# A change to a kernel

A Trainium2 kernel in Tile for eight cores. Each change is traced through the code before it is run; then its result is given, and at the end why.

## The inputs

From the reference program:

~~~python
kernel_name = 'mk_prb_d1_jaxref_r8_0e0523'
~~~

The reference program's inputs, by name, type and shape, before any split over the cores:

~~~text
L0_attn_x: bfloat16 [32, 256, 128]
L0_attn_Wq: bfloat16 [128, 128]
L0_attn_bq: bfloat16 [128]
L0_attn_Wk: bfloat16 [128, 128]
L0_attn_bk: bfloat16 [128]
L0_attn_Wv: bfloat16 [128, 128]
L0_attn_bv: bfloat16 [128]
L0_attn_Wl: bfloat16 [128, 128]
L0_attn_bl: bfloat16 [128]
L0_attn_Wo: bfloat16 [128, 128]
L0_attn_bo: bfloat16 [128]
L0_ffn_gate_w: bfloat16 [128, 8]
L0_ffn_gate_b: bfloat16 [8]
L0_ffn_w1: bfloat16 [8, 128, 512]
L0_ffn_b1: bfloat16 [8, 512]
L0_ffn_w2: bfloat16 [8, 512, 128]
L0_ffn_b2: bfloat16 [8, 128]
L0_ffn_ln_g: bfloat16 [128]
L0_ffn_ln_b: bfloat16 [128]
~~~

## The kernel

This version passes the check below.

~~~python
import numpy as np
import concourse.bass as bass
from concourse import mybir
from concourse.libnrt import PhysicalAddress, get_dma_mask_from_physical, logical_to_physical_core_id
dt = mybir.dt
AF = mybir.ActivationFunctionType
ALU = mybir.AluOpType
AX = mybir.AxisListType
BF, F32, I32 = dt.bfloat16, dt.float32, dt.int32
SHARD = ("core_a", "core_b", "hbm")
NT = 8
NB = 4
NS = 23
CSH = 40.0
def input_shard_spec():
    return {"L0_attn_x": (SHARD, None, None)}
def bc(ap, axis, shape):
    return ap.unsqueeze(axis).to_broadcast(shape)
def kernel(tc, ins, outs):
    nc = tc.nc
    out = outs[0][:, :, :]
    g = {k.replace("L0_attn_", "").replace("L0_ffn_", ""): v[tuple(slice(None) for _ in v.shape)] for k, v in ins.items()}
    from contextlib import ExitStack
    with ExitStack() as es:
        sp = es.enter_context(tc.sbuf_pool(name="sb", bufs=1))
        rot = es.enter_context(tc.sbuf_pool(name="rot", bufs=3))
        wtp = es.enter_context(tc.sbuf_pool(name="wtp", bufs=14))
        htp = es.enter_context(tc.sbuf_pool(name="htp", bufs=4))
        ps_s = es.enter_context(tc.psum_pool(name="ps_s", bufs=2))
        ps_al = es.enter_context(tc.psum_pool(name="ps_al", bufs=1))
        ps_g = es.enter_context(tc.psum_pool(name="ps_g", bufs=1))
        ps_y = es.enter_context(tc.psum_pool(name="ps_y", bufs=1))
        dp = es.enter_context(tc.tile_pool(name="dp", bufs=1, space=bass.MemoryType.DRAM))
        def T(shape, dtype=F32, name=None):
            return sp.tile(shape, dtype, name=name)
        nc.scalar.preload_act_table_set("natural_log_exp_and_others")
        x_sb = T([128, NT, 128], BF, "x_sb")
        xv = g["x"].rearrange("b (p h) d -> p b h d", h=2)
        x4 = x_sb[:].rearrange("p (b h) d -> p b h d", h=2)
        wk = T([128, 128], BF, "wk"); wl = T([128, 128], BF, "wl"); wq = T([128, 128], BF, "wq")
        wv = T([128, 128], BF, "wv"); wo = T([128, 128], BF, "wo"); gw = T([128, 8], BF, "gw")
        bcol = T([128, 3], BF, "bcol")
        w1 = T([128, 8, 512], BF, "w1"); w1r = T([128, 8, 512], BF, "w1r"); wb = T([128, 8, 1152], BF, "wb")
        gbb = T([128, 8], BF, "gbb")
        crow = T([1, 3, 128], BF, "crow")
        xs = dp.tile([NT * 128, 128], BF, name="xs")
        nc.sync.dma_start(out=x4[:, 0:1], in_=xv[:, 0:1])
        nc.sync.dma_start(out=wk[:], in_=g["Wk"])
        nc.sync.dma_start(out=wl[:], in_=g["Wl"])
        nc.sync.dma_start(out=wq[:], in_=g["Wq"])
        nc.sync.dma_start(out=bcol[:, 0:1], in_=g["bq"].unsqueeze(1))
        nc.sync.dma_start(out=x4[:, 1:4], in_=xv[:, 1:4])
        nc.sync.dma_start(out=wv[:], in_=g["Wv"])
        nc.sync.dma_start(out=gw[:], in_=g["gate_w"])
        nc.sync.dma_start(out=gbb[:], in_=g["gate_b"].partition_broadcast(128))
        nc.gpsimd.memset(w1r[96:128], 0.0)
        nc.sync.dma_start(out=w1[0:127], in_=g["w1"][:, 0:127, :].rearrange("e d f -> d e f"))
        nc.sync.dma_start(out=w1[127:128], in_=g["b1"].unsqueeze(0))
        nc.sync.dma_start(out=w1r[0:127], in_=g["w1"][:, 127, :].partition_broadcast(127))
        nc.sync.dma_start(out=wo[:], in_=g["Wo"])
        nc.sync.dma_start(out=bcol[:, 1:2], in_=g["bv"].unsqueeze(1))
        nc.sync.dma_start(out=bcol[:, 2:3], in_=g["bl"].unsqueeze(1))
        for i, n in enumerate(("bo", "ln_b", "ln_g")):
            nc.sync.dma_start(out=crow[:, i, :], in_=g[n].unsqueeze(0))
        def load_w2():
            nc.gpsimd.memset(wb[:, :, 1024:1152], 0.0)
            nc.sync.dma_start(out=wb[0:1, :, 1024:1152], in_=g["b2"].unsqueeze(0))
            for e in range(8):
                nc.sync.dma_start(out=wb[:, e, 512:1024].rearrange("p (c d) -> p c d", d=128),
                                  in_=g["w2"][e].rearrange("(c f) d -> f c d", f=128))
        def load_wt():
            _, vs = nc.values_load_multi_w_load_instructions(eid_i[0:1, 0:NS], engines=[mybir.EngineType.SP], min_val=0, max_val=7)
            for i in range(NS):
                wt[i] = wtp.tile([128, 1152], BF, name="wt", tag="wt")
                nc.sync.dma_start(out=wt[i][:], in_=wbf[:, bass.ds(vs[i] * 1152, 1152)])
        F16 = dt.float16
        ident = T([128, 128], BF, "ident"); utri = T([128, 128], BF, "utri"); ones = T([128, 128], BF, "ones")
        iop = T([128, 128], F32, "iop")
        pcol = T([128, 1], I32, "pcol"); pc2 = T([128, 1], I32, "pc2"); pc2f = T([128, 1], F32, "pc2f")
        iota8 = T([128, 8], F32, "iota8"); msk = T([128, 4], F32, "msk"); mskb = T([128, 4], BF, "mskb")
        tok16 = T([128, 16], F16, "tok16")
        iolane = T([128, 128, 16], F16, "iolane")
        tri8 = T([8, 2, 8], F32, "tri8"); tri = T([8, 9, 8], BF, "tri")
        iotaC = T([8, 8], F32, "iotaC"); iot23 = T([1, NS], F32, "iot23")
        iot_t = T([128, 1024], F16, "iot_t")
        epsc = T([128, 1], F32, "epsc"); cshc = T([128, 1], F32, "cshc")
        imp = dict(allow_small_or_imprecise_dtypes=True)
        nc.gpsimd.iota(iop[:], [[1, 128]], base=0, channel_multiplier=-1, **imp)
        nc.gpsimd.iota(pcol[:], [[0, 1]], base=0, channel_multiplier=1)
        nc.gpsimd.iota(iota8[:], [[1, 8]], base=0, channel_multiplier=0, **imp)
        nc.gpsimd.iota(tri8[:], [[0, 2], [1, 8]], base=0, channel_multiplier=-1, **imp)
        nc.gpsimd.iota(iotaC[:], [[128, 8]], base=0, channel_multiplier=0, **imp)
        nc.gpsimd.iota(iot23[:], [[1, NS]], base=0, channel_multiplier=0, **imp)
        nc.gpsimd.iota(tok16[:], [[0, 2], [128, NT]], base=0, channel_multiplier=1, **imp)
        nc.gpsimd.iota(iolane[:], [[1, 128], [0, 16]], base=0, channel_multiplier=0, **imp)
        nc.vector.memset(ones[:], 1.0)
        nc.vector.memset(epsc[:], 1e-5)
        nc.vector.memset(cshc[:], -CSH)
        nc.vector.tensor_scalar(ident[:], iop[:], 0.0, None, op0=ALU.is_equal)
        nc.vector.tensor_scalar(utri[:], iop[:], 0.0, None, op0=ALU.is_gt)
        nc.vector.tensor_scalar(pc2[:], pcol[:], 3, 3, op0=ALU.logical_shift_right, op1=ALU.bitwise_and)
        nc.vector.tensor_copy(pc2f[:], pc2[:])
        nc.vector.tensor_scalar(msk[:], iota8[:, 0:4], pc2f[:], None, op0=ALU.is_equal)
        nc.vector.tensor_scalar(mskb[:], iota8[:, 0:4], pc2f[:], None, op0=ALU.is_equal)
        for t in range(NT):
            nc.vector.tensor_scalar(tri[:, t, :], tri8[:, 0, :], 0.0, 128.0, op0=ALU.is_gt, op1=ALU.mult)
        nc.vector.tensor_scalar(tri[:, 8, :], tri8[:, 0, :], 0.0, None, op0=ALU.is_ge)
        st = T([128, NT, 6], F32, "st"); mv = T([128, NT, 2], F32, "mv")
        lnv = T([128, NT], F32, "lnv"); rstd = T([128, NT], F32, "rstd")
        xn = T([128, NT, 128], BF, "xn")
        xnT = T([128, NT * 128], BF, "xnT")
        xT = T([128, NT * 128], BF, "xT")
        def stats(t0, t1):
            for t in range(t0, t1):
                nc.vector.bn_stats(st[:, t, :], x_sb[:, t, :])
            for t in range(t0, t1):
                nc.vector.bn_aggr(mv[:, t, :], st[:, t, :])
        def ln_rstd(t0, t1):
            nc.scalar.activation(lnv[:, t0:t1], mv[:, t0:t1, 1], AF.Ln, bias=epsc[:])
            nc.scalar.activation(rstd[:, t0:t1], lnv[:, t0:t1], AF.Exp, scale=-0.5)
        def ln_x(eng, t0, t1):
            for t in range(t0, t1):
                eng.tensor_scalar(xn[:, t, :], x_sb[:, t, :], mv[:, t, 0:1], rstd[:, t:t + 1],
                                  op0=ALU.subtract, op1=ALU.mult)
        def ln_t(t0, t1):
            p = ps_y.tile([128, t1 - t0, 128], BF, name="ptr", tag="y0")
            for t in range(t0, t1):
                nc.tensor.transpose(p[:, t - t0, :], xn[:, t, :], ident[:])
            nc.vector.tensor_copy(xnT[:, t0 * 128:t1 * 128], p[:].rearrange("p a b -> p (a b)"))
        wT = T([128, 2, 128], BF, "wT")
        wkl = T([128, 2, 128], BF, "wkl")
        bqc = T([128, 1], F32, "bqc")
        bvb = T([128, 128], BF, "bvb")
        def wprep():
            p = ps_g.tile([128, 2, 128], BF, name="pw", tag="g")
            nc.tensor.transpose(p[:, 0, :], wk[:], ident[:])
            nc.scalar.copy(wT[:, 0, :], p[:, 0, :])
            nc.vector.tensor_copy(bqc[:], bcol[:, 0:1])
            p2 = ps_al.tile([128, 256], F32, name="pw2", tag="al")
            nc.tensor.matmul(p2[:, 0:128], lhsT=wT[:, 0, :], rhs=wl[:], start=True, stop=True)
            nc.scalar.copy(wkl[:, 0, :], p2[:, 0:128])
        def wprep_v():
            p = ps_g.tile([128, 2, 128], BF, name="pwv", tag="g")
            nc.tensor.transpose(p[:, 1, :], wv[:], ident[:])
            nc.vector.tensor_copy(wT[:, 1, :], p[:, 1, :])
            p2 = ps_al.tile([128, 256], F32, name="pwv2", tag="al")
            nc.tensor.matmul(p2[:, 128:256], lhsT=wT[:, 1, :], rhs=wl[:], start=True, stop=True)
            nc.vector.tensor_copy(wkl[:, 1, :], p2[:, 128:256])
        qT = T([128, NT * 128], BF, "qT")
        kT = T([128, NT * 128], BF, "kT")
        kz = T([128, 4, NT * 128], BF, "kz")
        vx = T([128, NT, 16, 9], BF, "vx")
        nc.gpsimd.memset(vx[:, :, :, 8:9], 1.0)
        def proj_qk(b):
            s, e = b * 256, b * 256 + 256
            p = ps_y.tile([128, 512], F32, name="pk", tag="y1")
            p2 = p
            if b == 0:
                p2 = ps_y.tile([128, 512], F32, name="pq", tag="y0")
            nc.tensor.matmul(p[:, 0:256], lhsT=wkl[:, 0, :], rhs=xnT[:, s:e], start=True, stop=True)
            nc.tensor.matmul(p2[:, 256:512], lhsT=wq[:], rhs=xnT[:, s:e], start=True, stop=True)
            if b == 0:
                nc.scalar.activation(qT[:, s:e], p2[:, 256:512], AF.Identity, bias=bqc[:])
                nc.vector.tensor_scalar(kz[:, 0, s:e], p[:, 0:256], msk[:, 0:1], None, op0=ALU.mult)
                nc.scalar.copy(kT[:, s:e], p[:, 0:256])
                for i in range(1, 4):
                    nc.vector.tensor_scalar(kz[:, i, s:e], kT[:, s:e], msk[:, i:i + 1], None, op0=ALU.mult)
            else:
                nc.vector.tensor_copy(kT[:, s:e], p[:, 0:256])
                nc.vector.tensor_scalar(qT[:, s:e], p[:, 256:512], bqc[:], None, op0=ALU.add)
                nd = 2 if b == 1 else 4
                for i in range(nd):
                    nc.vector.tensor_scalar(kz[:, i, s:e], kT[:, s:e], msk[:, i:i + 1], None, op0=ALU.mult)
                for i in range(nd, 4):
                    nc.gpsimd.tensor_tensor(kz[:, i, s:e], kT[:, s:e], mskb[:, i:i + 1].to_broadcast([128, 256]), op=ALU.mult)
        def proj_v(b):
            pv = ps_y.tile([128, 512], F32, name="pv", tag="y1")
            for h in range(2):
                t = 2 * b + h
                nc.tensor.matmul(pv[:, h * 128:h * 128 + 128], lhsT=xnT[:, t * 128:t * 128 + 128],
                                 rhs=wkl[:, 1, :], start=True, stop=True)
            nc.vector.tensor_copy(vx[:, 2 * b:2 * b + 2, :, 0:8].rearrange("p t h d -> p (t h) d"),
                                  pv[:, 0:256].rearrange("p (a d) -> p a d", d=8))
        attnT = T([128, NB, 256], BF, "attnT")
        scale = 1.0 / np.sqrt(8.0)
        def qk(b, u):
            jp, i = u // 4, u % 4
            s_ps = ps_s.tile([128, 2, 512], F32, name="s_ps", tag="s")
            for kb in range(2):
                for jj in range(2):
                    j = 2 * jp + jj
                    nc.tensor.matmul(s_ps[:, jj, kb * 256:kb * 256 + 256],
                                     lhsT=kz[32 * j:32 * j + 32, i, b * 256 + kb * 128:b * 256 + kb * 128 + 128],
                                     rhs=qT[32 * j:32 * j + 32, b * 256:b * 256 + 256], start=True, stop=True)
            P = rot.tile([128, 2, 512], BF, name="P", tag="P")
            nc.scalar.activation(P[:].rearrange("p a b -> p (a b)"), s_ps[:].rearrange("p a b -> p (a b)"),
                                 AF.Exp, scale=scale, bias=cshc[:])
            return P
        def av(b, u, P, o_ps):
            jp, i = u // 4, u % 4
            for jj in range(2):
                h = 4 * (2 * jp + jj) + i
                for qh in range(2):
                    for kb in range(2):
                        nc.tensor.matmul(o_ps[:, qh, h, :], lhsT=P[:, jj, kb * 256 + qh * 128:kb * 256 + qh * 128 + 128],
                                         rhs=vx[:, 2 * b + kb, h, :], start=(kb == 0), stop=(kb == 1))
        o_sb = T([128, NB, 2, 128], BF, "o_sb")
        def norm(b, o_ps):
            r = rot.tile([128, 2, 16], F32, name="rcp", tag="rcp")
            nc.vector.reciprocal(r[:], o_ps[:, :, :, 8])
            nc.vector.tensor_tensor(o_sb[:, b].rearrange("p t (h d) -> p (t h) d", d=8),
                                    o_ps[:, :, :, 0:8].rearrange("p t h d -> p (t h) d"),
                                    bc(r[:].rearrange("p t h -> p (t h)"), 2, [128, 32, 8]), op=ALU.mult)
        def norm_t(b):
            pt = ps_g.tile([128, 2, 128], BF, name="pot", tag="g")
            for h in range(2):
                nc.tensor.transpose(pt[:, h, :], o_sb[:, b, h, :], ident[:])
            nc.vector.tensor_copy(attnT[:, b, :], pt[:].rearrange("p a b -> p (a b)"))
        class Attn:
            def __init__(self, b, u):
                self.b, self.u = b, u
            def produce(self):
                self.P = qk(self.b, self.u)
            def consume(self):
                if self.u == 0:
                    als[self.b] = ps_al.tile([128, 2, 16, 9], F32, name="al", tag="al")
                av(self.b, self.u, self.P, als[self.b])
                if self.u == 7:
                    norm(self.b, als[self.b])
        als = {}
        eid_i = T([1, NS], I32, "eid_i")
        prob = T([128, 2, NT], F16, "prob")
        stok = T([128, NS], F32, "stok"); sprob = T([128, NS], F32, "sprob"); stok_i = T([128, NS], I32, "stok_i")
        xsl = T([128, NS, 128], BF, "xsl")
        S3 = [128, NT, 8]
        S4 = [128, 2, NT, 8]
        R = {}
        gwf = T([128, 8], F32, "gwf"); gw2 = T([128, 2, 8], BF, "gw2")
        def gate_w():
            pcs = ps_g.tile([128, 8], F32, name="pcs", tag="g")
            nc.tensor.matmul(pcs[:], lhsT=ones[:], rhs=gw[:], start=True, stop=True)
            nc.vector.scalar_tensor_tensor(gwf[:], pcs[:], -1.0 / 128, gw[:], op0=ALU.mult, op1=ALU.add)
            nc.vector.tensor_copy(gw2[:, 0, :], gwf[:])
            nc.vector.tensor_tensor(gw2[:, 1, :], gwf[:], gw2[:, 0, :], op=ALU.subtract)
        def xt_t():
            p = ps_y.tile([128, NT, 128], BF, name="ptr2", tag="y0")
            for t in range(NT):
                nc.tensor.transpose(p[:, t, :], x_sb[:, t, :], ident[:])
            nc.vector.tensor_copy(xT[:], p[:].rearrange("p a b -> p (a b)"))
        def route_gate():
            pg = R["pg"] = ps_y.tile([128, 512], F32, name="pg", tag="y1")
            for t in range(NT):
                for k in range(2):
                    nc.tensor.matmul(pg[:, t * 8:t * 8 + 8], lhsT=xT[:, t * 128:t * 128 + 128], rhs=gw2[:, k, :],
                                     start=(k == 0), stop=(k == 1))
        lg3 = T(S3, F32, "lg3"); lg4 = T(S3, F32, "lg4")
        mx = T(S3, F32, "mx"); mi = T(S3, dt.uint32, "mi"); mif = T([128, 2, NT], F32, "mif")
        oh = T(S4, F32, "oh"); cum = T(S3, BF, "cum"); dv = T([128, NT], F32, "dv"); ex = T([128, NT], F32, "ex")
        ex1 = T([128, NT], F32, "ex1"); pr0 = T([128, NT], F32, "pr0")
        def route_top():
            nc.vector.tensor_tensor(lg3[:], R["pg"][:, 0:64].rearrange("p (t e) -> p t e", e=8), bc(rstd[:], 2, S3), op=ALU.mult)
            nc.vector.tensor_tensor(lg4[:], lg3[:], bc(gbb[:], 1, S3), op=ALU.add)
            for t in range(NT):
                nc.vector.max(mx[:, t, :], lg4[:, t, :])
            for t in range(NT):
                nc.vector.max_index(mi[:, t, :], mx[:, t, :], lg4[:, t, :])
            nc.vector.tensor_tensor(dv[:], mx[:, :, 1], mx[:, :, 0], op=ALU.subtract)
            nc.vector.tensor_copy(mif[:], mi[:].rearrange("p t k -> p k t")[:, 0:2, :])
            nc.vector.tensor_tensor(oh[:].rearrange("p k t e -> p (k t) e"),
                                    bc(mif[:].rearrange("p k t -> p (k t)"), 2, [128, 16, 8]),
                                    bc(iota8[:], 1, [128, 16, 8]), op=ALU.is_equal)
            nc.vector.tensor_tensor(cum[:], oh[:, 0], oh[:, 1], op=ALU.add)
            nc.scalar.activation(ex[:], dv[:], AF.Exp, scale=1.0 / 0.9)
        ccm = T([8, 8], F32, "ccm"); ct = T([8, 1], F32, "ct"); ctb = T([8, 128], BF, "ctb"); po = T(S4, F32, "po")
        sl_i = T([128, 16], I32, "sl_i"); lt = T([128, 2, 16], I32, "lt"); ltf = T([128, 2, 16], F16, "ltf")
        ohl = T([128, 128, 16], F16, "ohl"); oht = T([128, NS, 16], F16, "oht"); rr = T([128, 2, NS, 16], F16, "rr")
        ee = T([1, NS, 8], F32, "ee"); ef = T([1, NS], F32, "ef")
        def route_count():
            c2 = cum[:].rearrange("p t e -> p (t e)")
            pc = R["pc"] = ps_g.tile([128, 512], F32, name="pcnt", tag="g")
            for t in range(NT):
                nc.tensor.matmul(pc[0:8, 128:129], lhsT=cum[:, t, :], rhs=ones[:, 0:1], start=(t == 0), stop=(t == NT - 1))
            nc.vector.tensor_scalar(ccm[:], iotaC[:], pc[0:8, 128:129], None, op0=ALU.is_lt, op1=ALU.add, accum_out=ct[:])
            nc.vector.tensor_scalar(ctb[:], ones[0:8, :], ct[:], None, op0=ALU.mult)
        def route_pos():
            c2 = cum[:].rearrange("p t e -> p (t e)")
            pc = R["pp"] = ps_y.tile([128, 512], F32, name="pcnt2", tag="y0")
            nc.tensor.matmul(pc[:, 0:64], lhsT=utri[:], rhs=c2, start=True, stop=False)
            for t in range(1, NT):
                nc.tensor.matmul(pc[:, 8 * t:64], lhsT=ones[:], rhs=c2[:, 0:64 - 8 * t], start=False, stop=False)
            nc.tensor.matmul(pc[:, 0:64], lhsT=ctb[:], rhs=tri[:, 0:8, :].rearrange("p a b -> p (a b)"), start=False, stop=True)
            nc.tensor.matmul(pc[:, 64:72], lhsT=ctb[:], rhs=tri[:, 8, :], start=True, stop=True)
        def route_slot():
            pc = R["pp"]
            nc.vector.tensor_tensor(po[:], oh[:], bc(pc[:, 0:64].rearrange("p (t e) -> p t e", e=8), 1, S4), op=ALU.mult)
            with nc.allow_low_precision(reason="integers below 4096"):
                nc.vector.tensor_reduce(sl_i[:], po[:].rearrange("p k t e -> p (k t) e"), AX.X, ALU.add)
            nc.vector.tensor_tensor(ee[:], bc(iot23[:], 2, [1, NS, 8]), bc(pc[0:1, 64:72], 1, [1, NS, 8]), op=ALU.is_ge)
            nc.vector.tensor_scalar(lt[:, 0, :], sl_i[:], 127, None, op0=ALU.bitwise_and)
            nc.vector.tensor_scalar(lt[:, 1, :], sl_i[:], 7, None, op0=ALU.logical_shift_right)
            nc.vector.tensor_reduce(ef[:], ee[:], AX.X, ALU.add)
            nc.vector.tensor_copy(ltf[:], lt[:])
            nc.vector.tensor_scalar(ex1[:], ex[:], 1.0, None, op0=ALU.add)
            nc.vector.tensor_tensor(oht[:], iolane[:, 0:NS, :], bc(ltf[:, 1, :], 1, [128, NS, 16]), op=ALU.is_equal)
            nc.vector.reciprocal(pr0[:], ex1[:])
            nc.vector.tensor_scalar(eid_i[:], ef[:], 7.0, None, op0=ALU.min)
            nc.vector.tensor_tensor(rr[:, 0], oht[:], bc(tok16[:], 1, [128, NS, 16]), op=ALU.mult)
            nc.vector.tensor_copy(prob[:, 0, :], pr0[:])
            nc.vector.tensor_tensor(prob[:, 1, :], pr0[:], ex[:], op=ALU.mult)
            nc.vector.tensor_tensor(ohl[:], iolane[:], bc(ltf[:, 0, :], 1, [128, 128, 16]), op=ALU.is_equal)
            nc.vector.tensor_tensor(rr[:, 1], oht[:], bc(prob[:].rearrange("p k t -> p (k t)"), 1, [128, NS, 16]), op=ALU.mult)
        def route_list():
            pz = R["pz"] = ps_y.tile([128, 2, NS], F32, name="pz", tag="y0")
            for kt in range(16):
                nc.tensor.matmul(pz[:].rearrange("p a n -> p (a n)"), lhsT=ohl[:, :, kt],
                                 rhs=rr[:, :, :, kt].rearrange("p a n -> p (a n)"), start=(kt == 0), stop=(kt == 15))
            nc.vector.tensor_copy(stok_i[:], pz[:, 0, :])
            for i in range(NS):
                nc.gpsimd.indirect_dma_start(xsl[:, i, :], None, xs[:], bass.IndirectOffsetOnAxis(stok_i[:, i:i + 1], 0))
        def route_fin():
            nc.vector.tensor_copy(stok[:], R["pz"][:, 0, :])
            nc.vector.tensor_copy(sprob[:], R["pz"][:, 1, :])
        WB = 1152
        wt = {}
        wbf = wb[:].rearrange("p e f -> p (e f)")
        xgT = T([128, NS, 128], BF, "xgT")
        hTs = {}
        ye = T([128, NS, 128], BF, "ye")
        def w1prep(a, z):
            for e in range(a, z):
                nc.vector.tensor_tensor(wb[:, e, 0:512], w1[:, e, :], w1r[:, e, :], op=ALU.subtract)
        def gather(a, z):
            p = ps_g.tile([128, 4, 128], BF, name="pxg", tag="g")
            for i in range(a, z):
                nc.tensor.transpose(p[:, i - a, :], xsl[:, i, :], ident[:])
            nc.vector.tensor_copy(xgT[0:127, a:z, :], p[0:127, 0:z - a, :])
        class Ffn:
            def __init__(self, a, z):
                self.a, self.z = a, z
            def produce(self):
                a, z = self.a, self.z
                h_ps = ps_s.tile([128, 2, 512], F32, name="h_ps", tag="s")
                for i in range(a, z):
                    for c in range(4):
                        nc.tensor.matmul(h_ps[:, i - a, c * 128:c * 128 + 128], lhsT=wt[i][:, c * 128:c * 128 + 128],
                                         rhs=xgT[:, i, :], start=True, stop=True)
                hTs[a] = hT = htp.tile([128, 2, 512], BF, name="hT", tag="hT")
                nc.scalar.activation(hT[:, 0:z - a, :].rearrange("p a b -> p (a b)"), h_ps[:, 0:z - a].rearrange("p a b -> p (a b)"), AF.Gelu)
            def consume(self):
                down(self.a, self.z)
        def down(a, z):
            ye_ps = ps_g.tile([128, 4, 128], F32, name="ye_ps", tag="g")
            for i in range(a, z):
                for c in range(4):
                    nc.tensor.matmul(ye_ps[:, i - a, :], lhsT=hTs[a][:, i - a, c * 128:c * 128 + 128],
                                     rhs=wt[i][:, 512 + c * 128:640 + c * 128], start=(c == 0), stop=False)
                nc.tensor.matmul(ye_ps[:, i - a, :], lhsT=ones[:], rhs=wt[i][:, 1024:1152], start=False, stop=True)
            nc.vector.tensor_copy(ye[:, a:z, :], ye_ps[:, 0:z - a, :])
        def combine(i, yy):
            cm = rot.tile([128, 1024], BF, name="cm", tag="cm")
            nc.vector.tensor_scalar(cm[:], iot_t[:], stok[:, i:i + 1], sprob[:, i:i + 1], op0=ALU.is_equal, op1=ALU.mult)
            for t in range(NT):
                nc.tensor.matmul(yy[t // 4][:, t % 4, :], lhsT=cm[:, t * 128:t * 128 + 128], rhs=ye[:, i, :],
                                 start=(i == 0 and t % 4 == 0), stop=(i == NS - 1), skip_group_check=True)
        zz = T([128, NT, 128], F32, "zz")
        gB = T([128, 128], F32, "gB"); cB = T([128, 128], F32, "cB")
        xc = T([128, NT, 128], F32, "xc")
        def consts():
            p0 = ps_g.tile([128, 8], F32, name="pbv", tag="g")
            nc.tensor.matmul(p0[:, 0:1], lhsT=wl[:], rhs=bcol[:, 1:2], start=True, stop=True)
            blf = T([128, 1], F32, "blf"); bvlc = T([128, 1], F32, "bvlc")
            nc.vector.tensor_copy(blf[:], bcol[:, 2:3])
            nc.vector.tensor_scalar(bvlc[:], p0[:, 0:1], blf[:], None, op0=ALU.add)
            nc.vector.tensor_scalar(bvb[:], ones[:], bvlc[:], None, op0=ALU.mult)
            p = ps_g.tile([128, 512], F32, name="pc", tag="g")
            nc.tensor.matmul(p[:, 0:128], lhsT=ones[0:1, :], rhs=crow[0:1, 2, :], start=True, stop=True)
            nc.tensor.matmul(p[:, 128:256], lhsT=bvb[:], rhs=wo[:], start=True, stop=False)
            nc.tensor.matmul(p[:, 128:256], lhsT=ones[0:1, :], rhs=crow[0:1, 0, :], start=False, stop=False)
            nc.tensor.matmul(p[:, 128:256], lhsT=ones[0:1, :], rhs=crow[0:1, 1, :], start=False, stop=True)
            nc.vector.tensor_copy(gB[:], p[:, 0:128])
            nc.vector.tensor_copy(cB[:], p[:, 128:256])
            nc.gpsimd.tensor_tensor(xc[:], x_sb[:], bc(cB[:], 1, [128, NT, 128]), op=ALU.add)
        st2 = T([128, NT, 6], F32, "st2"); mv2 = T([128, NT, 2], F32, "mv2")
        lv = T([128, NT], F32, "lv2"); rs = T([128, NT], F32, "rs2")
        zn = T([128, NT, 128], F32, "zn")
        def ffn_ln(yy):
            for t in range(NT):
                nc.vector.bn_stats(st2[:, t, :], yy[t // 4][:, t % 4, :])
                nc.vector.bn_aggr(mv2[:, t, :], st2[:, t, :])
            nc.scalar.activation(lv[:], mv2[:, :, 1], AF.Ln, bias=epsc[:])
            nc.scalar.activation(rs[:], lv[:], AF.Exp, scale=-0.5)
            for t in range(NT):
                nc.vector.tensor_scalar(zn[:, t, :], yy[t // 4][:, t % 4, :], mv2[:, t, 0:1], rs[:, t:t + 1],
                                        op0=ALU.subtract, op1=ALU.mult)
                if t % 2:
                    s2 = slice(t - 1, t + 1)
                    nc.gpsimd.tensor_tensor(zn[:, s2, :], zn[:, s2, :], bc(gB[:], 1, [128, 2, 128]), op=ALU.mult)
                    nc.gpsimd.tensor_tensor(zz[:, s2, :], zn[:, s2, :], xc[:, s2, :], op=ALU.add)
        mine = [T([128, 256], BF, f"mine{b}") for b in range(NB)]
        every = [T([128, 7, 256], BF, f"every{b}") for b in range(NB)]
        nc.gpsimd.iota(iot_t[:], [[1, 1024]], base=0, channel_multiplier=0, **imp)
        for b in range(NB):
            nc.gpsimd.memset(every[b][:], 0.0)
        nc.gpsimd.memset(xgT[96:128], 1.0)
        ov = out.rearrange("(r b) (p h) d -> b p r (h d)", b=NB, h=2)
        def final(b, cc):
            p = ps_g.tile([128, 512], F32, name="po", tag="g")
            for h in range(2):
                nc.tensor.matmul(p[:, h * 128:h * 128 + 128], lhsT=attnT[:, b, h * 128:h * 128 + 128], rhs=wo[:], start=True, stop=True)
            nc.vector.tensor_tensor(mine[b][:], p[:, 0:256], zz[:, 2 * b:2 * b + 2, :].rearrange("p a d -> p (a d)"), op=ALU.add)
            for arm in tc.SwitchCoreId([mybir.EngineType.Pool], n=128):
                lg = arm.logical
                rank = lg % 8
                phys = [logical_to_physical_core_id(lg - rank + r, arm.node_id_4, trn_type="TRN2") for r in range(8)]
                masks = [get_dma_mask_from_physical(phys[r], phys[0]) for r in range(8)]
                if rank == 0:
                    if b == 0:
                        cc.wait_entry_barrier(synchronizes=[e[:] for e in every])
                    cc.wait_inc(cc.sems[b], sum(bin(m).count("1") for m in masks[1:]), acquire=[every[b][:]])
                else:
                    pa = PhysicalAddress.from_phys(phys[0])
                    cc.remote_dma(every[b][:, rank - 1, :], mine[b][:], remote_sem=cc.sems[b], pid=pa.pnc,
                                  routing_id=pa.rid, dma_engine_mask=masks[rank])
            nc.sync.dma_start(out=ov[b][:, 0, :], in_=mine[b][:])
            nc.sync.dma_start(out=ov[b][:, 1:8, :], in_=every[b][:])
        def store_xs():
            nc.sync.dma_start(out=xs[:].rearrange("(t p) r -> p t r", p=128), in_=xn[:])
        yy = []
        def open_y():
            yy.append(ps_y.tile([128, 4, 128], F32, name="y0", tag="y0"))
            yy.append(ps_y.tile([128, 4, 128], F32, name="y1", tag="y1"))
        def comb(i):
            if not yy:
                open_y()
            combine(i, yy)
        EXPSET = "natural_log_exp_and_others"
        ffn_at = list(range(0, NS, 2))
        NA = 4
        jobs = [Attn(b, u) for b in range(2) for u in range(8)]
        jobs += [Ffn(a, min(a + 2, NS)) for a in ffn_at[:NA]]
        jobs += [Attn(2, u) for u in range(8)]
        jobs += [Ffn(a, min(a + 2, NS)) for a in ffn_at[NA:]]
        jobs += [Attn(3, u) for u in range(8)]
        nj = len(jobs)
        nA, n2, nB, n3 = 16, 16 + NA, 24 + NA, 24 + len(ffn_at)
        fill = {n: [] for n in range(nj)}
        def at(n, f, *a):
            fill[n].append((f, a))
        at(0, stats, 2, 8)
        at(0, ln_rstd, 2, 8)
        at(0, xt_t)
        at(0, gate_w)
        at(0, ln_x, nc.gpsimd, 2, 8)
        at(0, store_xs)
        at(2, route_gate)
        at(2, route_top)
        at(4, ln_t, 2, 4)
        at(5, route_count)
        at(5, proj_qk, 1)
        at(6, route_pos)
        at(6, proj_v, 1)
        at(6, route_slot)
        at(6, load_w2)
        at(8, norm_t, 0)
        at(9, route_list)
        at(9, w1prep, 0, 8)
        at(9, route_fin)
        at(9, load_wt)
        at(11, ln_t, 4, 8)
        at(12, proj_qk, 2)
        at(12, proj_v, 2)
        at(13, proj_qk, 3)
        at(13, proj_v, 3)
        at(13, gather, 0, 4)
        at(15, consts)
        at(15, gather, 4, 8)
        at(17, norm_t, 1)
        at(n2, gather, 8, 12)
        at(n2 + 3, gather, 12, 16)
        at(n2 + 6, gather, 16, 20)
        at(nB, gather, 20, 23)
        for k in range(2 * NA):
            at(n2 + k, comb, k)
        at(nB + 1, norm_t, 2)
        at(nB, comb, 8) if False else None
        k = 2 * NA
        for n in range(n3, nj):
            for _ in range(2):
                if k < NS:
                    at(n, comb, k)
                    k += 1
        E = mybir.EngineType
        with tc.manual_schedule(engines={E.PE, E.Activation, E.DVE, E.Pool}):
            stats(0, 2)
            ln_rstd(0, 2)
            wprep()
            ln_x(nc.vector, 0, 2)
            ln_t(0, 2)
            proj_qk(0)
            def prod(n):
                if n in (nA, nB):
                    nc.scalar.preload_act_table_set("gelu_and_others")
                if n in (n2, n3):
                    nc.scalar.preload_act_table_set(EXPSET)
                jobs[n].produce()
            prod(0)
            wprep_v()
            prod(1)
            proj_v(0)
            with tc.collective(replica_groups=[list(range(8))], shared_outs=[e[:] for e in every], sems=NB) as cc:
                for n in range(nj):
                    if n + 2 < nj:
                        prod(n + 2)
                    jobs[n].consume()
                    for f, a in fill[n]:
                        f(*a)
                while k < NS:
                    comb(k)
                    k += 1
                ffn_ln(yy)
                norm_t(3)
                for b in range(4):
                    final(b, cc)
~~~

## The check

Each version is built for the chip and then run in the instruction-level simulator with its race detector on. The run must end, and the outputs must be finite and agree with the reference within bounds. A version can fail by a data race, a semaphore race, a deadlock, NaN or inf, wrong values, a read of memory that it has not written, or a refusal by the build. The simulator fills memory that was never written with NaN and refuses most reads of bytes that still belong to an earlier tile. Tile gives a tile its slot at its first write; tiles of one tag take their slots in the order in which the code first writes them, while other ready work may be reordered; a deadlock over slots is found when the kernel is built.

## Change 1, to the kernel above

~~~diff
--- before.py
+++ after.py
@@ -40,7 +40,7 @@
         wk = T([128, 128], BF, "wk"); wl = T([128, 128], BF, "wl"); wq = T([128, 128], BF, "wq")
         wv = T([128, 128], BF, "wv"); wo = T([128, 128], BF, "wo"); gw = T([128, 8], BF, "gw")
         bcol = T([128, 3], BF, "bcol")
-        w1 = T([128, 8, 512], BF, "w1"); w1r = T([128, 8, 512], BF, "w1r"); wb = T([128, 8, 1152], BF, "wb")
+        w1 = T([127, 8, 512], BF, "w1"); w1r = T([127, 8, 512], BF, "w1r"); wb = T([128, 8, 1152], BF, "wb")
         gbb = T([128, 8], BF, "gbb")
         crow = T([1, 3, 128], BF, "crow")
         xs = dp.tile([NT * 128, 128], BF, name="xs")
@@ -53,17 +53,15 @@
         nc.sync.dma_start(out=wv[:], in_=g["Wv"])
         nc.sync.dma_start(out=gw[:], in_=g["gate_w"])
         nc.sync.dma_start(out=gbb[:], in_=g["gate_b"].partition_broadcast(128))
-        nc.gpsimd.memset(w1r[96:128], 0.0)
-        nc.sync.dma_start(out=w1[0:127], in_=g["w1"][:, 0:127, :].rearrange("e d f -> d e f"))
-        nc.sync.dma_start(out=w1[127:128], in_=g["b1"].unsqueeze(0))
-        nc.sync.dma_start(out=w1r[0:127], in_=g["w1"][:, 127, :].partition_broadcast(127))
+        nc.sync.dma_start(out=w1[:], in_=g["w1"][:, 0:127, :].rearrange("e d f -> d e f"))
+        nc.sync.dma_start(out=w1r[:], in_=g["w1"][:, 127, :].partition_broadcast(127))
+        nc.sync.dma_start(out=wb[127:128, :, 0:512], in_=g["b1"].unsqueeze(0))
         nc.sync.dma_start(out=wo[:], in_=g["Wo"])
         nc.sync.dma_start(out=bcol[:, 1:2], in_=g["bv"].unsqueeze(1))
         nc.sync.dma_start(out=bcol[:, 2:3], in_=g["bl"].unsqueeze(1))
         for i, n in enumerate(("bo", "ln_b", "ln_g")):
             nc.sync.dma_start(out=crow[:, i, :], in_=g[n].unsqueeze(0))
         def load_w2():
-            nc.gpsimd.memset(wb[:, :, 1024:1152], 0.0)
             nc.sync.dma_start(out=wb[0:1, :, 1024:1152], in_=g["b2"].unsqueeze(0))
             for e in range(8):
                 nc.sync.dma_start(out=wb[:, e, 512:1024].rearrange("p (c d) -> p c d", d=128),
@@ -92,19 +90,19 @@
         nc.gpsimd.iota(iotaC[:], [[128, 8]], base=0, channel_multiplier=0, **imp)
         nc.gpsimd.iota(iot23[:], [[1, NS]], base=0, channel_multiplier=0, **imp)
         nc.gpsimd.iota(tok16[:], [[0, 2], [128, NT]], base=0, channel_multiplier=1, **imp)
-        nc.gpsimd.iota(iolane[:], [[1, 128], [0, 16]], base=0, channel_multiplier=0, **imp)
         nc.vector.memset(ones[:], 1.0)
         nc.vector.memset(epsc[:], 1e-5)
         nc.vector.memset(cshc[:], -CSH)
         nc.vector.tensor_scalar(ident[:], iop[:], 0.0, None, op0=ALU.is_equal)
         nc.vector.tensor_scalar(utri[:], iop[:], 0.0, None, op0=ALU.is_gt)
-        nc.vector.tensor_scalar(pc2[:], pcol[:], 3, 3, op0=ALU.logical_shift_right, op1=ALU.bitwise_and)
-        nc.vector.tensor_copy(pc2f[:], pc2[:])
-        nc.vector.tensor_scalar(msk[:], iota8[:, 0:4], pc2f[:], None, op0=ALU.is_equal)
-        nc.vector.tensor_scalar(mskb[:], iota8[:, 0:4], pc2f[:], None, op0=ALU.is_equal)
-        for t in range(NT):
-            nc.vector.tensor_scalar(tri[:, t, :], tri8[:, 0, :], 0.0, 128.0, op0=ALU.is_gt, op1=ALU.mult)
-        nc.vector.tensor_scalar(tri[:, 8, :], tri8[:, 0, :], 0.0, None, op0=ALU.is_ge)
+        def masks():
+            nc.vector.tensor_scalar(pc2[:], pcol[:], 3, 3, op0=ALU.logical_shift_right, op1=ALU.bitwise_and)
+            nc.vector.tensor_copy(pc2f[:], pc2[:])
+            nc.vector.tensor_scalar(msk[:], iota8[:, 0:4], pc2f[:], None, op0=ALU.is_equal)
+            nc.vector.tensor_scalar(mskb[:], iota8[:, 0:4], pc2f[:], None, op0=ALU.is_equal)
+        def tris():
+            nc.vector.tensor_scalar(tri[:, 0:8, :], bc(tri8[:, 0, :], 1, [8, 8, 8]), 0.0, 128.0, op0=ALU.is_gt, op1=ALU.mult)
+            nc.vector.tensor_scalar(tri[:, 8, :], tri8[:, 0, :], 0.0, None, op0=ALU.is_ge)
         st = T([128, NT, 6], F32, "st"); mv = T([128, NT, 2], F32, "mv")
         lnv = T([128, NT], F32, "lnv"); rstd = T([128, NT], F32, "rstd")
         xn = T([128, NT, 128], BF, "xn")
@@ -135,7 +133,6 @@
             p = ps_g.tile([128, 2, 128], BF, name="pw", tag="g")
             nc.tensor.transpose(p[:, 0, :], wk[:], ident[:])
             nc.scalar.copy(wT[:, 0, :], p[:, 0, :])
-            nc.vector.tensor_copy(bqc[:], bcol[:, 0:1])
             p2 = ps_al.tile([128, 256], F32, name="pw2", tag="al")
             nc.tensor.matmul(p2[:, 0:128], lhsT=wT[:, 0, :], rhs=wl[:], start=True, stop=True)
             nc.scalar.copy(wkl[:, 0, :], p2[:, 0:128])
@@ -151,6 +148,7 @@
         kz = T([128, 4, NT * 128], BF, "kz")
         vx = T([128, NT, 16, 9], BF, "vx")
         nc.gpsimd.memset(vx[:, :, :, 8:9], 1.0)
+        nc.gpsimd.iota(iolane[:], [[1, 128], [0, 16]], base=0, channel_multiplier=0, **imp)
         def proj_qk(b):
             s, e = b * 256, b * 256 + 256
             p = ps_y.tile([128, 512], F32, name="pk", tag="y1")
@@ -328,7 +326,7 @@
         ye = T([128, NS, 128], BF, "ye")
         def w1prep(a, z):
             for e in range(a, z):
-                nc.vector.tensor_tensor(wb[:, e, 0:512], w1[:, e, :], w1r[:, e, :], op=ALU.subtract)
+                nc.vector.tensor_tensor(wb[0:127, e, 0:512], w1[:, e, :], w1r[:, e, :], op=ALU.subtract)
         def gather(a, z):
             p = ps_g.tile([128, 4, 128], BF, name="pxg", tag="g")
             for i in range(a, z):
@@ -398,10 +396,12 @@
                     nc.gpsimd.tensor_tensor(zz[:, s2, :], zn[:, s2, :], xc[:, s2, :], op=ALU.add)
         mine = [T([128, 256], BF, f"mine{b}") for b in range(NB)]
         every = [T([128, 7, 256], BF, f"every{b}") for b in range(NB)]
-        nc.gpsimd.iota(iot_t[:], [[1, 1024]], base=0, channel_multiplier=0, **imp)
-        for b in range(NB):
-            nc.gpsimd.memset(every[b][:], 0.0)
-        nc.gpsimd.memset(xgT[96:128], 1.0)
+        nc.gpsimd.memset(wb[:, :, 1024:1152], 0.0)
+        zero = T([128, 1792], BF, "zero")
+        def fills():
+            nc.sync.dma_start(out=xgT[127:128], in_=bc(ones[0:1, :], 1, [1, NS, 128]))
+            for b in range(NB):
+                nc.sync.dma_start(out=every[b][:].rearrange("p a b -> p (a b)"), in_=zero[:])
         ov = out.rearrange("(r b) (p h) d -> b p r (h d)", b=NB, h=2)
         def final(b, cc):
             p = ps_g.tile([128, 512], F32, name="po", tag="g")
@@ -423,6 +423,8 @@
                                   routing_id=pa.rid, dma_engine_mask=masks[rank])
             nc.sync.dma_start(out=ov[b][:, 0, :], in_=mine[b][:])
             nc.sync.dma_start(out=ov[b][:, 1:8, :], in_=every[b][:])
+        def iot_init():
+            nc.gpsimd.iota(iot_t[:], [[1, 1024]], base=0, channel_multiplier=0, **imp)
         def store_xs():
             nc.sync.dma_start(out=xs[:].rearrange("(t p) r -> p t r", p=128), in_=xn[:])
         yy = []
@@ -461,7 +463,9 @@
         at(6, proj_v, 1)
         at(6, route_slot)
         at(6, load_w2)
-        at(8, norm_t, 0)
+        at(1, fills)
+        at(10, norm_t, 0)
+        at(6, iot_init)
         at(9, route_list)
         at(9, w1prep, 0, 8)
         at(9, route_fin)
@@ -491,10 +495,13 @@
                     k += 1
         E = mybir.EngineType
         with tc.manual_schedule(engines={E.PE, E.Activation, E.DVE, E.Pool}):
+            nc.vector.memset(zero[:], 0.0)
             stats(0, 2)
             ln_rstd(0, 2)
             wprep()
+            masks()
             ln_x(nc.vector, 0, 2)
+            nc.vector.tensor_copy(bqc[:], bcol[:, 0:1])
             ln_t(0, 2)
             proj_qk(0)
             def prod(n):
@@ -507,17 +514,19 @@
             wprep_v()
             prod(1)
             proj_v(0)
-            with tc.collective(replica_groups=[list(range(8))], shared_outs=[e[:] for e in every], sems=NB) as cc:
-                for n in range(nj):
-                    if n + 2 < nj:
-                        prod(n + 2)
-                    jobs[n].consume()
-                    for f, a in fill[n]:
-                        f(*a)
-                while k < NS:
-                    comb(k)
-                    k += 1
-                ffn_ln(yy)
-                norm_t(3)
-                for b in range(4):
-                    final(b, cc)
+            tris()
+            for n in range(nj):
+                if n == 12:
+                    cc = es.enter_context(tc.collective(replica_groups=[list(range(8))], shared_outs=[e[:] for e in every], sems=NB))
+                if n + 2 < nj:
+                    prod(n + 2)
+                jobs[n].consume()
+                for f, a in fill[n]:
+                    f(*a)
+            while k < NS:
+                comb(k)
+                k += 1
+            ffn_ln(yy)
+            norm_t(3)
+            for b in range(4):
+                final(b, cc)
~~~

### Trace

1. Hunks, in order.
 - `w1` and `w1r` go from 128 to 127 partitions, and the memset of `w1r[96:128]` goes. `b1` is now DMAed to `wb[127:128, :, 0:512]`.
 - The memset of `wb[:, :, 1024:1152]` leaves `load_w2` and stands before the manual schedule.
 - The iota of `iolane` moves behind the memset of `vx`. The mask and `tri` lines become `masks()` and `tris()`, with the eight `tri` writes made one.
 - The copy to `bqc` moves. `w1prep` writes `wb[0:127, ...]`.
 - `zero` is new. `fills` writes `xgT[127:128]` and the four `every` tiles by DMA, replacing five Pool memsets. The iota of `iot_t` moves to fill 6.
 - `norm_t(0)` moves from fill 8 to fill 10 (tag `g`).
 - The collective is entered at `n == 12` through `es`.

2. Is every byte of `wb` written before `load_wt` copies it? Per expert there are 1152 columns. Columns 0:512 get rows 0..126 from `w1prep` and row 127 from `in_=g["b1"].unsqueeze(0)`, shape [1, 8, 512] on both sides. Columns 512:1024 get all 128 rows from `w2`. Columns 1024:1152 get zeros, then row 0 gets `b2`. The memset is emitted before `load_w2` runs in fill 6, so the order zero, then `b2`, is the traced one and Tile orders that overlap. In fill 9, `w1prep, 0, 8` precedes `load_wt`. Coverage is complete, and row 127 has the old value: b1 - 0 = b1.

3. Are the operands of `w1prep` legal? Output [127, 512], inputs [127, 512], all starting at partition 0, so both SBUF inputs start in the same quadrant. The Trainium skill's hang condition for two SBUF inputs asks for different start quadrants, which is absent here. `w1[:]` takes `g["w1"][:, 0:127, :]` rearranged to [127, 8, 512], and `w1r[:]` takes a broadcast over 127. Shapes match.

4. Is `xgT` whole when `Ffn.produce` reads all 128 rows? `gather` writes rows 0:127 of slots a..z: 0..3 first, 20..22 last. Row 127 comes from `bc(ones[0:1, :], 1, [1, NS, 128])`, that is [1, 1, 128] broadcast to [1, 23, 128], onto `xgT[127:128]` of [1, 23, 128]. A repeated source is allowed in a DMA; the destination names each element once. The old memset also covered rows 96..126, but those are rewritten by `gather` before each use. `fills` is traced at n=1, while the first FFN product is job 16, produced at n=14. The matmul then depends on that DMA.

5. Could the `fills` DMA read unwritten bytes? `nc.vector.memset(zero[:], 0.0)` is the first manual DVE line, traced before n=1. `zero` is 1792 wide, and `every[b]` is 7 × 256 = 1792. dtypes are both bf16, so HWDGE makes no cast. `ones` is set well before.

6. Does the zero fill stay ahead of a peer's remote write? The fill is traced at n=1, the collective with `shared_outs=[e[:] for e in every]` at n=12. Rank 0 calls `cc.wait_entry_barrier(synchronizes=...)` and then `wait_inc`. The fill is now a DMA rather than a Pool write, so it is complete only at its full semaphore count. Tile owns that wait for an access traced earlier on the same tiles named by `shared_outs`. The internals of the collective's entry are not printed. What is printed keeps fill before entry before remote DMA, as the old order did. On ranks 1..7 `every` holds the zeros that `ov[b][:, 1:8, :]` stores, finite and written.

7. Does entering through `es` break anything? `nj` = 16 + 4 + 8 + 8 + 8 = 44, so `n == 12` is met once, and `cc` exists before `final`. The `manual_schedule` block now closes first and the collective closes afterwards, when `es` unwinds. As the last context entered it leaves before the pools, so the `every` tiles still exist. Whether the builder minds the crossed nesting is not visible in the printed lines; no printed line forbids it.

8. Are the moved constants ready? `msk` is read by `proj_qk(0)`; `masks()` is called after `wprep()` and before it. `mskb` is first read in `proj_qk(1)` on Pool at n=5. `bqc` is copied before `ln_t`, hence before `proj_qk(0)`; `wprep` itself never reads it. `tri` is read in `route_pos` at n=6, while `tris()` runs before the loop. `iolane` is read in `route_slot`, traced later than its iota. `iot_t` is written in fill 6 and read first by `combine` at n2 = 20. Each is a tracked read after a write.

9. Is the combined `tri` write right? `tri8[:, 0, :]` is [8, 8]; the broadcast inserts axis 1 to give [8, 8, 8], equal to `tri[:, 0:8, :]`. The ninth slice keeps its own `is_ge` line. The values are unchanged: 128 where the difference is positive.

10. Tag `g`, one slot: does moving `norm_t(0)` make a cycle? The order around it is `pcs` (n=0), `pcnt` (n=5), `pot` (n=10), `pxg` (n=13). `pcnt` is last read by DVE in `route_count` at n=5. `pot` is transposed from `o_sb[:, 0]`, written by `norm` at n=7, and evacuated in the same call. No later `g` tile is first written in between, so PE and DVE agree on the order. `attnT[:, 0]` is read only in `final`.

11. SP-side cycle? `fills` needs only `zero` and `ones`; neither depends on an SP load that stands behind it. The `b1` load depends on no compute. `load_wt` with its 14 slots for 23 tiles is untouched. Pool loses the memsets of `w1r`, `every` and `xgT`, and its iota of `iot_t`, with no inputs, moves to n=6.

12. Space: `zero` adds 3584 bytes per partition. Summing the fixed tiles gives about 135,400 bytes; `rot` adds 12,672, `wtp` 32,256 and `htp` 8,192, in all about 188,500. The usable limit the Trainium skill gives under SBUF is about 208 KiB, 212,992 bytes. About 24 KiB stays free.

13. Weighing: every moved constant has its writer before its reader, the 127-row split covers row 127 on both matmul operands, and the slot order stays consistent. The riskiest new access is the DMA fill of `every` against remote writes; it closes by the fill's place at n=1 ahead of the entry at `if n == 12:` with those same tiles as `shared_outs`. The crossed context nesting is the remaining uncertainty. A pass is expected.

Verdict before the run: it passes the check (chance of passing: 82 in 100).

### Result

The version passed the check.

## Why change 1 passed

A near version failed with a data race:

~~~text
concourse.bass_interp.WorkerRaceCondition: Worker process crashed during simulation: 1 (exit code 1)
Worker 1 raised bass_rust.RaceCondition: Multi-core race on every0_249: prior op issued by core 0, current op issued by core 7 (detected on core 0)
WRITE(every0_249) without proper synchronization with prior op WRITE(every0_249) that updates DMAHW5_88 to 64, but this WRITE only waited on DMAHW5_88 >= 0. The prior op is SDMA packets on HWDGE queue of SP (qSPDynamicHW) engines 0,1,2,3,4,5,6,7,8,9,10,11,12,13,14,15 (#29 on engine 0).
[cut]
~~~

From that version to this one:

~~~diff
--- before.py
+++ after.py
@@ -464,5 +464,5 @@
         at(6, route_slot)
         at(6, load_w2)
-        at(8, fills)
+        at(1, fills)
         at(10, norm_t, 0)
         at(6, iot_init)
@@ -516,16 +516,17 @@
             proj_v(0)
             tris()
-            with tc.collective(replica_groups=[list(range(8))], shared_outs=[e[:] for e in every], sems=NB) as cc:
-                for n in range(nj):
-                    if n + 2 < nj:
-                        prod(n + 2)
-                    jobs[n].consume()
-                    for f, a in fill[n]:
-                        f(*a)
-                while k < NS:
-                    comb(k)
-                    k += 1
-                ffn_ln(yy)
-                norm_t(3)
-                for b in range(4):
-                    final(b, cc)
+            for n in range(nj):
+                if n == 12:
+                    cc = es.enter_context(tc.collective(replica_groups=[list(range(8))], shared_outs=[e[:] for e in every], sems=NB))
+                if n + 2 < nj:
+                    prod(n + 2)
+                jobs[n].consume()
+                for f, a in fill[n]:
+                    f(*a)
+            while k < NS:
+                comb(k)
+                k += 1
+            ffn_ln(yy)
+            norm_t(3)
+            for b in range(4):
+                final(b, cc)
~~~

The riskiest edit replaces the Pool memsets of `every` with DMA fills. In `final`, ranks 1 to 7 push `mine[b]` into that tile on rank 0 with `cc.remote_dma`. A fill landing late could overwrite a peer's slice.

Two lines keep the order. `at(1, fills)` traces the zero DMAs in loop trip 1, and `if n == 12:` opens the collective later, with those tiles as `shared_outs`. The fills are therefore writes that precede the entry. `cc.wait_entry_barrier(synchronizes=[e[:] for e in every])` stands in rank 0's arm only, is the same in the near version, and did not put the peers' writes behind the fill there. Nor does `cc.wait_inc`: it only declares the count, and rank 0's later accesses of `every[b]` wait for it.

The near version opened the collective before the loop and ran `at(8, fills)` inside it. Its message shows what is lost: core 0's SP DMA write of `every0_249` raises `DMAHW5_88` to 64, while the write issued by core 7, its `remote_dma` (the only write to another core's tile in the printed code), "only waited on DMAHW5_88 >= 0". The entry covered nothing of a fill traced after it.

The deciding rule, that entry covers only writes traced earlier, comes from the message together with the two differing hunks. The Trainium skill says that a DMA has landed only at its full semaphore count. Behaviour on a chip: not run.

The trace in hindsight. The forecast was right. Step 6 decided it: fill at n=1, entry at n=12, then the remote DMA, and it said that a DMA fill is complete only at its full count.

Step 6 rested on a guess, "Tile owns that wait", since the collective's internals are not printed. The near version's race supports it, because the order vanishes once the fill is traced after entry. Step 7 left the crossed nesting of contexts open; the pass settles that the builder and simulator accept it.

The recounted figures hold: 44 jobs, 1792 columns, first FFN product at n=14, and about 188,500 bytes with 24 KiB free.

To carry over. When the initialisation of a buffer that peers write remotely is moved or turned into a DMA, check that it is traced before the collective naming that buffer in `shared_outs` is entered.
